# A change to a kernel

A Trainium2 kernel in raw Bass. Each change is traced through the code before it is run; then its result is given, and at the end why.

## The inputs

The reference program's inputs, by name, type and shape:

~~~text
x: float32 [100000, 128]
src: int32 [25000]
dst: int32 [25000]
edge_attr_16: float32 [25000, 16]
edge_attr_64: float32 [25000, 64]
L0_gnn_W: float32 [128, 256]
L0_gnn_b: float32 [128]
L1_gnn_Wl: float32 [128, 128]
L1_gnn_bl: float32 [128]
L1_gnn_Wr: float32 [128, 128]
L1_gnn_br: float32 [128]
L1_gnn_att: float32 [128]
L1_gnn_bias: float32 [128]
L2_gnn_W_sim: float32 [128, 64]
L2_gnn_b_sim: float32 [64]
L2_gnn_w_vec: float32 [64, 1]
L2_gnn_b_vec: float32 [1]
L2_gnn_W1: float32 [128, 64]
L2_gnn_b1: float32 [64]
L2_gnn_W2: float32 [64, 128]
L2_gnn_b2: float32 [128]
L3_gnn_global_state: float32 [64]
L3_gnn_msg_w1: float32 [256, 128]
L3_gnn_msg_b1: float32 [128]
L3_gnn_msg_w2: float32 [128, 128]
L3_gnn_msg_b2: float32 [128]
L3_gnn_upd_w1: float32 [320, 128]
L3_gnn_upd_b1: float32 [128]
L3_gnn_upd_w2: float32 [128, 128]
L3_gnn_upd_b2: float32 [128]
L3_gnn_ln_gamma: float32 [128]
L3_gnn_ln_beta: float32 [128]
~~~

## The kernel

This version passes the check below. Parts that the changes do not touch are left out, as marked.

~~~python
import concourse.bass as bass
from concourse import mybir
from contextlib import ExitStack
F32 = mybir.dt.float32
I32 = mybir.dt.int32
# ... lines 6 to 11 stand in the diff
G = K * P
H = 64
UNROLL = 4
EPS = 1e-5
BIG = 1e38
NOWHERE = 1 << 20
ATT_SLOPE = 0.2
OUT_SLOPE = 0.01
def round_up(n, m):
    return -(-n // m) * m
class Tally:
# ... lines 23 to 36 left out
def dma_steps(eng, body, tallies, steps, first, last):
    for t in range(first):
        body(t, t % UNROLL)
    with eng.Fori(first, last - UNROLL + 1, UNROLL) as i:
# ... lines 41 to 44 left out
    for tally in tallies:
        tally.leave((last - first) // UNROLL)
    for t in range(last, steps):
# ... lines 48 to 58 left out
def tiles(buf):
    return [buf[:, k * P:(k + 1) * P] for k in range(K)]
def build(nc, v, out):
    N = v["x"].shape[0]
    GROUPS = v["dst_windows"].shape[0]
    NODE_GROUPS = -(-N // G)
    ctx = ExitStack()
    with ctx:
        def sb(name, shape, dt=F32):
            return ctx.enter_context(nc.sbuf_tensor(name, shape, dt))
        def sem(name):
            return ctx.enter_context(nc.semaphore(name))
        def pair(name):
            return [sem(f"{name}_even"), sem(f"{name}_odd")]
        def dram(name, shape):
            return nc.dram_tensor(name, shape, F32, kind="Internal").ap()
        tables = [dram(f"state_{n}", (N, D)) for n in (1, 2, 3)]
        dst1_turned = dram("dst1_turned", (GROUPS, P, G))
        dst3 = dram("dst_state_3", (GROUPS * G, D))
        edge_x = [dram(f"x_at_{n}", (GROUPS * 2 * P, G // 2)) for n in ("src", "dst")]
        readout = dram("readout", (N + 2 * G, D))
# ... lines 80 to 82 left out
        arena = sb("arena", [P, RING * G])
        bank = [ctx.enter_context(nc.psum_tensor(f"bank{i}", [P, G], F32)) for i in range(8)]
        class Rings:
            def __init__(self):
                self.used = 0
            def __call__(self, n):
                at = [arena[:, (self.used + i) * G:(self.used + i + 1) * G] for i in range(n)]
                self.used += n
                assert self.used <= RING - 4
                return at
        restart = [arena[:, i * G:(i + 1) * G] for i in range(RING - 4, RING)]
        ident = sb("ident", [P, P])
        one = sb("one", [1, 1])
        half_neg = sb("half_neg", [P, 3 * K])
        w = {}
        for name in ("Wl", "Wr", "Wlr", "W_self", "W_nbr", "Wlin", "att_relu", "att_lin", "msg1x", "msg2",
                     "upd1x", "upd1a", "upd2"):
# ... lines 100 to 107 stand in the diff
            col[name] = sb("c_" + name, [P, 1])
# ... lines 109 to 115 stand in the diff
        for name in ("gamma", "beta"):
            wide[name] = sb("n_" + name, [P, G])
        src_index = sb("src_index", [P, GROUPS * K], I32)
        dst_index = sb("dst_index", [P, GROUPS * K], I32)
        src_value = sb("src_value", [P, GROUPS * K])
        spare_row = sb("spare_row", [P, K])
        earlier = sb("earlier", [P, K, G])
        put_first, put_last = (sb(f"put_at_{n}", [P, GROUPS * K], I32) for n in ("first", "last"))
        index_now = [sb(f"index_now{i}", [P, 2 * K], I32) for i in range(2)]
        put_now = [sb(f"put_now{i}", [P, K], I32) for i in range(2)]
        add_now = [sb(f"add_now{i}", [P, K], I32) for i in range(4)]
        src_now = sb("src_now", [P, K])
        repeats = sb("repeats", [P, K])
        detour = sb("detour", [P, K])
        gate = [sb(f"gate{i}", [P, K]) for i in range(2)]
        stats = sb("stats", [P, 3 * K, 6])
        gap, spread, gap2, shift = (sb(n, [P, 3 * K]) for n in ("gap", "spread", "gap2", "shift"))
        root, inverse_root, square, product, factor = (
            sb(n, [P, 3 * K]) for n in ("root", "inverse_root", "square", "product", "factor"))
        mean2, var, rstd = ([sb(f"{n}{i}", [P, 3 * K]) for i in range(2)] for n in ("mean2", "var", "rstd"))
        max_run = [sb(f"max_run{i}", [P, G + 1]) for i in range(2)]
        def prepare():
            loads = sem("weights_loaded")
            idm = sem("identity_made")
            ready = sem("operands_ready")
            products = sem("products_ready")
            made = sem("prep_made")
            stored = sem("masks_stored")
            W0 = arena[:, 0:2 * P]
            used = [6 * G]
            def scratch(partitions, n):
                used[0] += n
                return arena[0:partitions, used[0] - n:used[0]]
            win_i = sb("windows", [GROUPS, G + 2], I32)
# ... lines 150 to 156 stand in the diff
            src_i = sb("src_row_i", [GROUPS, G], I32)
            ones_wide = scratch(P, P)
            att_s = sb("att_s", [P, 2])
            raw_gamma, raw_beta = scratch(P, P), scratch(P, P)
            def as_col(a):
                return a.rearrange("(p a) -> p a", a=1)
            def as_row(a):
# ... lines 164 to 170 stand in the diff
                (w["upd1g"][:], v["L3_gnn_upd_w1"][2 * D:2 * D + H, :]), (w["upd2"][:], v["L3_gnn_upd_w2"]),
                (col["L0_b"][:], as_col(v["L0_gnn_b"])), (col["bl"][:], as_col(v["L1_gnn_bl"])),
                (col["br"][:], as_col(v["L1_gnn_br"])), (col["bias"][:], as_col(v["L1_gnn_bias"])),
                (col["att"][:], as_col(v["L1_gnn_att"])), (col["b_sim"][:], as_col(v["L2_gnn_b_sim"])),
                (col["b1"][:], as_col(v["L2_gnn_b1"])), (col["w_vec"][:], v["L2_gnn_w_vec"]),
                (col["b_vec"][:], as_row(v["L2_gnn_b_vec"]).to_broadcast([P, 1])),
                (col["glob"][:], as_col(v["L3_gnn_global_state"])), (col["msg_b1"][:], as_col(v["L3_gnn_msg_b1"])),
# ... lines 178 to 184 stand in the diff
                (win_i[:], v["dst_windows"]), (src_index[:], v["src_tiles"]), (dst_index[:], v["dst_tiles"]),
                (neighbour[0][:], v["dst_before_tiles"]), (neighbour[1][:], v["dst_next_tiles"]),
                (src_i[:], v["src_rows"]),
            ]
            with nc.Block() as block:
                @block.sync
                def _(sp):
                    for to, of in pieces:
                        sp.dma_start(to, of).then_inc(loads, 16)
                    sp.wait_ge(made, 2)
                    for m in mask_rows:
# ... lines 196 to 202 left out
                                       pattern=[[-1, P]], channel_multiplier=1).then_inc(idm, 1)
                    pool.iota(spare_row[:], pattern=[[P, K]], base=N, channel_multiplier=1,
                              allow_small_or_imprecise_dtypes=True)
                    pool.memset(earlier[:], 1.0).then_inc(idm, 1)
                    pool.wait_ge(idm, 3)
                    pool.affine_select(out=earlier[:], in_=earlier[:], compare_op=ALU.is_gt, fill=0.0, base=0,
                                       pattern=[[P, K], [-1, G]], channel_multiplier=1).then_inc(idm, 1)
                @block.vector
                def _(dve):
                    dve.memset(selector[:], 0.0)
# ... lines 213 to 218 stand in the diff
                        dve.memset(gate[i][:], 0.0)
                        dve.memset(max_run[i][:], 0.0)
                    for i in range(2):
                        dve.memset(mean2[i][:], 0.0)
                        dve.memset(var[i][:], 1.0)
                        dve.memset(rstd[i][:], 1.0)
                    dve.wait_ge(loads, 16 * len(pieces))
                    dve.wait_ge(idm, 4)
                    dve.drain()
                    for i in range(3):
                        dve.memset(selector[32 * i:32 * i + 1, :], 1.0)
                    dve.tensor_scalar(att_s[:, 0:1], col["att"][:], 1.0 - ATT_SLOPE, None, ALU.mult)
                    dve.tensor_scalar(att_s[:, 1:2], col["att"][:], ATT_SLOPE, None, ALU.mult).then_inc(ready, 1)
                    dve.drain()
                    dve.tensor_scalar(w["att_relu"][:], ones_wide[:], att_s[:, 0:1], None, ALU.mult)
                    dve.tensor_scalar(w["att_lin"][:], ones_wide[:], att_s[:, 1:2], None, ALU.mult)
                    dve.tensor_tensor(w["Wlr"][:], w["Wl"][:], w["Wr"][:], ALU.add)
                    dve.scalar_tensor_tensor(w["Wlin"][:], w["Wl"][:], OUT_SLOPE, ident[:], ALU.mult, ALU.add)
                    dve.tensor_tensor(col["bl_br"][:], col["bl"][:], col["br"][:], ALU.add)
                    dve.tensor_tensor(col["bl_bias"][:], col["bl"][:], col["bias"][:], ALU.add)
                    for k in range(K):
                        at = slice(k * P, (k + 1) * P)
# ... lines 241 to 246 stand in the diff
                    left = {n: bias_row.get(n, r.get(n)) for n in row}
                    for i in range(3):
                        for n in row:
                            dve.tensor_copy(part[n][i][:], left[n][:])
                        dve.drain()
                        for n in row:
                            for k in range(K):
                                at = slice(k * P, (k + 1) * P)
                                dve.tensor_copy(row[n][32 * i:32 * i + 32, at], part[n][i][32 * i:32 * i + 32, :])
                            if i < 2:
                                dve.tensor_tensor(rest[n][i][:], left[n][:], part[n][i][:], ALU.subtract)
                                left[n] = rest[n][i]
                        dve.drain()
# ... lines 260 to 264 left out
                    dve.drain()
                    dve.tensor_scalar(mask["restart"], mask["goes_on"], -1.0, BIG, ALU.add, ALU.mult)
                    dve.tensor_scalar(mask["restart_back"], mask["restart_back"], -1.0, BIG, ALU.add, ALU.mult)
                    dve.tensor_scalar(mask["is_first"], mask["goes_on"], -1.0, 1.0, ALU.mult,
                                      ALU.add).then_inc(made, 1)
                    for put, at_end in ((put_first, differs[0]), (put_last, differs[1])):
                        dve.scalar_tensor_tensor(put[:], dst_index[:], -float(NOWHERE), at_end[:], ALU.add, ALU.mult)
                    dve.drain()
# ... lines 273 to 277 left out
                    dve.drain()
                    dve.tensor_scalar(src_index[:], src_index[:], float(N - 1), None, ALU.min)
                    dve.wait_ge(products, 1)
                    dve.tensor_copy(w["W_nbr"][:], bank[1][:, 0:P])
                    dve.tensor_tensor(col["msg_c"][:], bank[2][:, 0:1], col["msg_b1"][:], ALU.add)
                    dve.tensor_tensor(col["upd_c_node"][:], bank[3][:, 0:1], col["upd_b1"][:], ALU.add)
                    dve.drain()
                    dve.scalar_tensor_tensor(w["W_self"][:], bank[0][:, 0:P], 1.0, w["W_nbr"][:], ALU.mult, ALU.subtract)
                    dve.tensor_tensor(col["upd_c_edge"][:], bank[4][:, 0:1], col["upd_c_node"][:], ALU.add)
                    dve.drain()
                    dve.tensor_tensor(w["W_self"][:], w["W_self"][:], ident[:], ALU.add)
                    dve.drain()
                @block.tensor
                def _(pe):
# ... lines 292 to 296 left out
                    pe.matmul(bank[4][:, 0:1], w["upd1a"][:], col["msg_b2"][:], start=True, stop=True).then_inc(products, 1)
# ... lines 298 to 311 left out
        def ln_stats(dve, buf, at):
            for k, tile in enumerate(tiles(buf)):
                dve.bn_stats(stats[:, at * K + k, :], tile)
        def ln_means(dve, n, u):
            dve.tensor_tensor(gap[:, 0:n], stats[:, 0:n, 1], stats[:, 0:n, 4], ALU.subtract)
            dve.scalar_tensor_tensor(spread[:, 0:n], stats[:, 0:n, 2], D * EPS, stats[:, 0:n, 5], ALU.add, ALU.add)
            dve.tensor_tensor(mean2[u % 2][:, 0:n], stats[:, 0:n, 1], stats[:, 0:n, 4], ALU.add)
        def ln_gap_squared(dve, n):
            dve.scalar_tensor_tensor(gap2[:, 0:n], gap[:, 0:n], 0.25, gap[:, 0:n], ALU.mult, ALU.mult)
        def ln_sum(dve, n, u):
            return dve.scalar_tensor_tensor(var[u % 2][:, 0:n], spread[:, 0:n], 1.0 / D, gap2[:, 0:n], ALU.mult,
                                            ALU.add)
        def ln_variance(dve, n, u):
            dve.drain()
            ln_means(dve, n, u)
            dve.drain()
            ln_gap_squared(dve, n)
            dve.drain()
# ... lines 330 to 332 left out
        def ln_root(act, n, u, root_ready):
            act.activation(root[:, 0:n], var[(u - 1) % 2][:, 0:n], ACT.Sqrt).then_inc(root_ready, 1)
        def ln_newton_1(dve, n, t, root_ready):
            dve.wait_ge(root_ready, t + 1)
            dve.reciprocal(inverse_root[:, 0:n], root[:, 0:n])
        def ln_newton_2(dve, n):
            dve.tensor_tensor(square[:, 0:n], inverse_root[:, 0:n], inverse_root[:, 0:n], ALU.mult)
        def ln_newton_3(dve, n, u):
            dve.tensor_tensor(product[:, 0:n], square[:, 0:n], var[(u - 1) % 2][:, 0:n], ALU.mult)
        def ln_newton_4(dve, n):
            dve.tensor_scalar(factor[:, 0:n], product[:, 0:n], -0.5, 1.5, ALU.mult, ALU.add)
        def ln_newton_5(dve, n, u):
            return dve.tensor_tensor(rstd[u % 2][:, 0:n], inverse_root[:, 0:n], factor[:, 0:n], ALU.mult)
        def ln_shift(dve, n, u, ago=2):
            made = dve.scalar_tensor_tensor(shift[:, 0:n], mean2[(u - ago) % 2][:, 0:n], -0.5,
                                            rstd[(u - ago + 1) % 2][:, 0:n], ALU.mult, ALU.mult)
            dve.drain()
            return made
        def ln_apply(eng, to, of, at, u, ago=2):
            for k in range(K):
                c = at * K + k
                last = eng.tensor_scalar(tiles(to)[k], tiles(of)[k], rstd[(u - ago + 1) % 2][:, c:c + 1],
                                         shift[:, c:c + 1], ALU.mult, ALU.add)
            return last
        def ln_apply_act(act, to, of, at, u, ago=2):
            for k in range(K):
                c = at * K + k
                last = act.activation(tiles(to)[k], tiles(of)[k], ACT.Identity, bias=shift[:, c:c + 1],
                                      scale=rstd[(u - ago + 1) % 2][:, c:c + 1])
            return last
        def turn(pe, to, of, width=D):
            for k in range(K):
                last = pe.transpose(to[0:width, k * P:(k + 1) * P], of[:, k * width:(k + 1) * width], ident[:])
            return last
        def natural_product(pe, to, turned, weight, bias_row):
            rows = weight.shape[0]
            pe.matmul(to[:], selector[:], bias_row[:], start=True, stop=False, skip_group_check=True)
            for k in range(K):
                last = pe.matmul(to[:, k * P:(k + 1) * P], turned[0:rows, k * P:(k + 1) * P], weight[:],
                                 start=False, stop=k == K - 1, skip_group_check=True)
            return last
        def engine_steps(name, *engines):
            return [sem(f"{name}_{e}_step") for e in engines or ("sp", "pool", "act", "dve", "pe")]
        def sp_program(sp, every, name, groups, loads, stores, steps, first_full, end_full):
            loaded = Tally(pair(f"{name}_loaded"), len(loads))
            stored = Tally(pair(f"{name}_stored"), len(stores))
            waited = sem(f"{name}_sp_waited")
# ... lines 380 to 385 left out
            def await_stores(u):
                if stores:
                    stored.wait(sp, (u - 1) % 2)
                    sp.sem_inc(waited, 1)
            def body(t, u):
                await_step(sp, t, every)
                sp.sem_inc(waited, 1)
# ... lines 393 to 411 left out
        def pool_program(pool, every, name, groups, gathers, scatter, steps, first_full, end_full, norms=0,
                         put=None, add_index=None):
            indexed = sem(f"{name}_index_copied")
            checked = sem(f"{name}_index_checked")
            powered = sem(f"{name}_powered")
# ... lines 417 to 434 left out
            def start_gathers(t, u):
                if isinstance(t, int) and not t + 2 < groups:
                    return
                for n, (ring, table, index) in enumerate(gathers):
                    for k in range(K):
                        at = n * K + k
# ... lines 441 to 503 left out
        def load_rows(table):
            return lambda buf, b: (buf, group_rows(table, b))
# ... lines 506 to 515 left out
        def pass_nodes_a():
            assert NODE_GROUPS == UNROLL * GROUPS
            new = Rings()
            at = new(2)
            halves = [(q, at[q // 2][:, q % 2 * G // 2:(q % 2 + 1) * G // 2]) for q in range(UNROLL)]
            x, x1, x2, y1 = (new(4) for _ in range(4))
# ... lines 522 to 525 left out
            sp_step, pool_step, act_step, dve_step, pe_step = every
            x1t_out, h_out = sem("na_x1_turned"), sem("na_h_done")
            rstd_ready, shift_ready = sem("na_rstd"), sem("na_shift")
            warm = sem("na_table_loaded")
            cleared, spare_cleared = sem("arena_cleared"), sem("spare_rows_cleared")
            indexed, checked = sem("na_index_copied"), sem("na_index_checked")
            gathered = Tally(pair("na_gathered"), 2)
            LAST = 7
            STEPS = NODE_GROUPS + LAST
            RANGE = full_range(NODE_GROUPS, LAST, 3)
            def place_half(quarter, step):
                q, buf = quarter
                return buf, edge_x[q // 2][bass.ds((step - q) * (2 * P // UNROLL) + q % 2 * P, P), :]
            with nc.Block() as block:
# ... lines 540 to 550 left out
                def _(pool):
# ... lines 552 to 572 left out
                    first, last = RANGE
# ... lines 574 to 586 left out
                def _(act):
                    act.sem_inc(act_step, 1)
                    def body(t, u):
# ... lines 590 to 592 left out
                        act.wait_ge(shift_ready, t + 1)
                        ln_apply_act(act, x2[(u - 6) % 4], y1[(u - 6) % 4], 1, u, 1)
                        act.wait_ge(h_out, t + 1)
                        act.activation(hr[u % 2], b_h[:], ACT.Relu, scale=1.0 - OUT_SLOPE).then_inc(act_step, 1)
                    act.wait_ge(cleared, 2)
                    act.activation(x1t[0], zeros, ACT.Copy).then_inc(warm, 1)
                    act.wait_ge(warm, 1)
                    steps_of(act, body, STEPS)
                @block.vector
                def _(dve):
                    dve.memset(arena[:, 0:RING // 2 * G], 0.0).then_inc(cleared, 1)
                    dve.sem_inc(dve_step, 1)
                    def body(t, u):
                        await_step(dve, t, every)
                        ln_stats(dve, x[u % 4], 0)
                        ln_stats(dve, y1[(u - 5) % 4], 1)
                        dve.drain()
                        ln_means(dve, 2 * K, u)
                        dve.wait_ge(rstd_ready, t + 1)
                        ln_shift(dve, 2 * K, u, 1).then_inc(shift_ready, 1)
                        ln_gap_squared(dve, 2 * K)
                        ln_apply(dve, x1[(u - 1) % 4], x[(u - 1) % 4], 0, u, 1)
                        dve.drain()
                        ln_sum(dve, 2 * K, u)
                        dve.tensor_tensor(y1[(u - 4) % 4], hr[(u - 1) % 2], b_lin[(u - 1) % 2][:],
                                          ALU.add).then_inc(dve_step, 1)
                    dve.wait_ge(cleared, 2)
                    steps_of(dve, body, STEPS)
                @block.tensor
                def _(pe):
                    pe.sem_inc(pe_step, 1)
                    def body(t, u):
                        await_step(pe, t, every)
                        turn(pe, b_x1t, x1[(u - 2) % 4]).then_inc(x1t_out, 1)
                        natural_product(pe, b_h, x1t[(u - 1) % 2], w["Wl"], row["xl_bias"]).then_inc(h_out, 1)
                        natural_product(pe, b_lin[u % 2], x1t[(u - 1) % 2], w["Wlin"],
                                        row["xl_bias_lin"]).then_inc(pe_step, 1)
                    pe.wait_ge(cleared, 2)
                    steps_of(pe, body, STEPS)
# ... lines 632 to 648 stand in the diff
                @block.sync
# ... lines 650 to 671 stand in the diff
                def _(act):
# ... lines 673 to 718 stand in the diff
                    pe.sem_inc(pe_step, 1)
                    def body(t, u):
                        await_step(pe, t, every)
                        turn(pe, b_readt, read[u % 4]).then_inc(readt_out, 1)
                        turn(pe, b_x3t, x3[(u - 6) % 4]).then_inc(x3t_out, 1)
                        pe.matmul(b_act1[0:H, :], w["W1"][:], readt[(u - 1) % 2], start=True,
# ... lines 725 to 731 stand in the diff
        def pass_l0():
            new = Rings()
            xs, xd, run, d1, d1t, yn, is_first = (new(4) for _ in range(7))
            xst, xdt, own, yt = (new(2) for _ in range(4))
            b_xs, b_xd, b_nbr, b_self, b_y, b_d1 = bank[0], bank[1], bank[2:4], bank[4], bank[5], bank[6]
            every = engine_steps("l0")
            sp_step, pool_step, act_step, dve_step, pe_step = every
            xs_out, xd_out, self_out, y_out, d1_out = (
                sem(f"l0_{n}") for n in ("src_turned", "dst_turned", "self_done", "sum_turned", "state_turned"))
            STEPS = GROUPS + 8
            RANGE = full_range(GROUPS, 8)
            with nc.Block() as block:
                @block.sync
                def _(sp):
                    sp_program(sp, every, "l0", GROUPS,
# ... lines 747 to 749 left out
                               [(8, d1t, from_end(load_turned(dst1_turned)))], STEPS, *RANGE)
                @block.gpsimd
                def _(pool):
                    pool_program(pool, every, "l0", GROUPS, [],
                                 (7, d1, tables[0]), STEPS, *RANGE, 1,
                                 put=lambda b: put_first[:, bass.ds((GROUPS - 1 - b) * K, K)])
                @block.scalar
                def _(act):
                    act.sem_inc(act_step, 1)
                    def body(t, u):
                        await_step(act, t, every)
                        act.wait_ge(xs_out, t + 1)
                        act.activation(xst[u % 2], b_xs[:], ACT.Copy)
                        act.wait_ge(xd_out, t + 1)
                        act.activation(xdt[u % 2], b_xd[:], ACT.Copy)
                        act.wait_ge(self_out, t + 1)
                        act.activation(own[u % 2], b_self[:], ACT.Identity, bias=col["L0_b"][:])
                        act.wait_ge(y_out, t + 1)
                        act.activation(yn[(u - 3) % 4], b_y[:], ACT.Copy).then_inc(act_step, 1)
                    steps_of(act, body, STEPS)
                @block.vector
                def _(dve):
                    dve.sem_inc(dve_step, 1)
                    def body(t, u):
# ... lines 774 to 778 left out
                        dve.drain()
# ... lines 780 to 784 left out
                        ln_variance(dve, K, u).then_inc(dve_step, 1)
# ... lines 786 to 800 left out
        def pass_l1():
            new = Rings()
# ... lines 803 to 806 left out
            at = new(6)
            weight = [at[0:3], at[3:6]]
            temp = new(3)
            at = new(6)
            below = [at[0:3], at[3:6]]
            b_xs, b_u, b_v, b_xl, b_own, b_logit, b_own_logit = (
                bank[0], bank[1], bank[2], bank[3], bank[4], bank[5:7], bank[7])
            every = engine_steps("l1")
            sp_step, pool_step, act_step, dve_step, pe_step = every
            xs_out, u_out, v_out, xl_out, own_out, own_logit_out, y_out, z_out, b0_free, v_free = (
                sem(f"l1_{n}") for n in ("src_turned", "u_done", "v_done", "xl_done", "own_done", "own_logit_done",
                                         "sum_turned", "z_turned", "src_copied", "v_used"))
            shift_ready = sem("l1_shift")
            STEPS = GROUPS + 11
            RANGE = full_range(GROUPS, 11)
            to_late = [(d1t[i], d1t_late[i]) for i in range(4)]
            with nc.Block() as block:
# ... lines 824 to 834 left out
                def _(act):
                    act.sem_inc(act_step, 1)
                    def body(t, u):
# ... lines 838 to 840 left out
                        act.activation(v_lin[u % 2], b_v[:], ACT.Identity, bias=col["bl_br"][:]).then_inc(v_free, 1)
                        act.wait_ge(xs_out, t + 1)
                        act.activation(xst[u % 4], b_xs[:], ACT.Copy).then_inc(b0_free, 1)
                        act.wait_ge(shift_ready, t + 1)
# ... lines 845 to 849 left out
                        for k in range(K):
                            act.activation(tiles(yn[(u - 7) % 4])[k], tiles(b_xs)[k], ACT.Copy,
                                           scale=inverse_z[(u - 1) % 2][:, k:k + 1])
# ... lines 853 to 859 left out
                        act.activation(own_logit[u % 2], b_own_logit[:], ACT.Copy).then_inc(act_step, 1)
                    steps_of(act, body, STEPS)
                @block.vector
                def _(dve):
# ... lines 864 to 872 left out
                    dve.memset(max_run[1][:], 0.0).then_inc(dve_step, 1)
                    def body(t, u):
# ... lines 875 to 878 left out
                        ln_shift(dve, K, u).then_inc(shift_ready, 1)
# ... lines 880 to 887 left out
                        dve.drain()
# ... lines 889 to 892 left out
                        dve.drain()
# ... lines 894 to 898 left out
                        dve.drain()
# ... lines 900 to 902 left out
                        dve.drain()
# ... lines 904 to 906 left out
                        ln_variance(dve, K, u).then_inc(dve_step, 1)
                    steps_of(dve, body, STEPS)
                @block.tensor
                def _(pe):
                    pe.sem_inc(pe_step, 1)
                    def product(to, parts):
                        for n, (weights, turned) in enumerate(parts):
                            last = pe.matmul(to[:], w[weights][:], turned, start=n == 0, stop=n == len(parts) - 1)
                        return last
                    def body(t, u):
                        await_step(pe, t, every)
                        product(b_v, (("Wlr", d1t[(u - 1) % 4]),)).then_inc(v_out, 1)
                        turn(pe, b_xs, xs[u % 4]).then_inc(xs_out, 1)
                        product(b_u, (("Wl", xst[(u - 1) % 4]), ("Wr", d1t[(u - 1) % 4]))).then_inc(u_out, 1)
                        pe.wait_ge(v_free, t + 1)
                        for k in range(K):
                            last = pe.matmul(b_v[:, k:k + 1], tiles(z_all[(u - 1) % 2])[k][0:1, :], one[:],
                                             start=True, stop=True)
                        last.then_inc(z_out, 1)
                        pe.wait_ge(b0_free, t + 1)
                        turn(pe, b_xs, yt[(u - 7) % 4]).then_inc(y_out, 1)
                        product(b_xl, (("Wl", xst[(u - 2) % 4]),)).then_inc(xl_out, 1)
                        product(b_own, (("Wl", d1t[(u - 2) % 4]),)).then_inc(own_out, 1)
# ... lines 930 to 934 left out
        def pass_l2():
            new = Rings()
            xd, xd_late, source, summed = (new(4) for _ in range(4))
            xdt, hidden, msg = (new(2) for _ in range(3))
            at = new(2 * K)
# ... lines 940 to 943 left out
            sp_step, pool_step, act_step, dve_step, pe_step = every
            xd_out, hidden_out, gate_out, sum_out = (
                sem(f"l2_{n}") for n in ("dst_turned", "hidden_done", "gate_done", "sum_done"))
            src_copied = sem("l2_src_copied")
            STEPS = GROUPS + 5
            RANGE = full_range(GROUPS, 5)
            with nc.Block() as block:
# ... lines 951 to 958 left out
                def _(act):
                    act.sem_inc(act_step, 1)
                    def body(t, u):
# ... lines 962 to 970 left out
                        act.activation(summed[(u - 4) % 4], b_sum[:], ACT.Copy).then_inc(act_step, 1)
                    steps_of(act, body, STEPS)
                @block.vector
                def _(dve):
                    dve.sem_inc(dve_step, 1)
                    def body(t, u):
# ... lines 977 to 983 left out
                        dve.drain()
# ... lines 985 to 987 left out
                        dve.drain()
                        for k in range(K):
                            dve.scalar_tensor_tensor(unused, same[u % 2][k], 1.0, earlier[:, k, :], ALU.mult,
                                                     ALU.mult, accum_out=repeats[:, k:k + 1])
                            dve.drain()
                        dve.tensor_scalar(repeats[:], repeats[:], 0.0, None, ALU.is_gt)
                        dve.tensor_tensor(detour[:], spare_row[:], src_now[:], ALU.subtract)
                        dve.drain()
                        dve.tensor_tensor(detour[:], detour[:], repeats[:], ALU.mult)
                        dve.drain()
                        dve.tensor_tensor(add_now[(u - 3) % 4][:], detour[:], src_now[:], ALU.add).then_inc(dve_step, 1)
                    dma_steps(dve, body, (), STEPS, *RANGE)
                @block.tensor
                def _(pe):
                    pe.sem_inc(pe_step, 1)
                    def body(t, u):
# ... lines 1004 to 1007 left out
                        for k in range(K):
                            last = pe.matmul(b_gate[:, k:k + 1], hidden[(u - 1) % 2][0:H, k * P:(k + 1) * P],
                                             col["w_vec"][:], start=True, stop=True)
                        last.then_inc(gate_out, 1)
                        for m in range(K):
                            for k in range(K):
                                last = pe.matmul(tiles(b_sum)[m], tiles(same[(u - 1) % 2][k])[m],
                                                 tiles(msg[(u - 1) % 2])[k], start=k == 0, stop=k == K - 1)
                        last.then_inc(sum_out, 1)
# ... lines 1017 to 1019 left out
        def pass_l3():
            new = Rings()
            xs, attr, d3, goes_on, d3_late, d3t, d3b, y4, y5, res = (new(4) for _ in range(10))
            xst, attrt, m1, total, degree, mean, h, n4 = (new(2) for _ in range(8))
            ones, scaled, count = (new(1)[0] for _ in range(3))
            b_xs, b_msg1, b_d3, b_msg, b_u, b_delta = bank[0], bank[1], bank[2], bank[3:5], bank[5], bank[6:8]
            every = engine_steps("l3")
            sp_step, pool_step, act_step, dve_step, pe_step = every
            xs_out, attr_out, attr_free, d3_out, m1_out, u_out = (
                sem(f"l3_{n}") for n in ("src_turned", "attr_turned", "attr_copied", "dst_turned", "msg1_done",
                                         "upd1_done"))
            shift_ready, root_ready, warm = sem("l3_shift"), sem("l3_root"), sem("l3_table_loaded")
            STEPS = GROUPS + 12
            RANGE = full_range(GROUPS, 12)
            with nc.Block() as block:
# ... lines 1035 to 1045 left out
                def _(act):
                    act.sem_inc(act_step, 1)
                    def body(t, u):
# ... lines 1049 to 1053 left out
                        act.activation(attrt[u % 2][0:H, :], b_msg1[0:H, :], ACT.Copy).then_inc(attr_free, 1)
# ... lines 1055 to 1060 left out
                        act.wait_ge(shift_ready, t + 1)
                        ln_apply_act(act, n4[(u - 8) % 2], y4[(u - 8) % 4], 0, u)
                        ln_apply_act(act, res[(u - 11) % 4], y5[(u - 11) % 4], 1, u).then_inc(act_step, 1)
                    act.activation(root[:], var[0][:], ACT.Sqrt).then_inc(warm, 1)
                    act.wait_ge(warm, 1)
                    steps_of(act, body, STEPS)
                @block.vector
                def _(dve):
                    dve.memset(ones, 1.0).then_inc(dve_step, 1)
                    def body(t, u):
# ... lines 1071 to 1075 left out
                        ln_shift(dve, 2 * K, u).then_inc(shift_ready, 1)
                        dve.tensor_tensor(y4[(u - 6) % 4], d3_late[(u - 6) % 4], b_delta[(u - 1) % 2][:], ALU.add)
                        dve.tensor_tensor(d3b[(u - 6) % 4], d3_late[(u - 6) % 4], wide["beta"][:], ALU.add)
                        ln_newton_1(dve, 2 * K, t, root_ready)
                        dve.drain()
                        dve.tensor_scalar(count, degree[u % 2], 1.0, None, ALU.max)
                        dve.tensor_tensor(scaled, n4[(u - 9) % 2], wide["gamma"][:], ALU.mult)
                        ln_newton_2(dve, 2 * K)
                        dve.drain()
# ... lines 1085 to 1087 left out
                        dve.drain()
                        ln_newton_4(dve, 2 * K)
                        dve.tensor_tensor(mean[u % 2], total[u % 2], count, ALU.mult)
                        dve.drain()
# ... lines 1092 to 1094 left out
                        ln_variance(dve, 2 * K, u).then_inc(dve_step, 1)
                    steps_of(dve, body, STEPS)
                @block.tensor
                def _(pe):
                    pe.sem_inc(pe_step, 1)
                    def body(t, u):
                        await_step(pe, t, every)
                        turn(pe, b_xs, xs[u % 4]).then_inc(xs_out, 1)
                        turn(pe, b_msg1, attr[u % 4], H).then_inc(attr_out, 1)
                        turn(pe, b_d3, d3[(u - 1) % 4]).then_inc(d3_out, 1)
                        pe.matmul(b_u[:], w["upd1x"][:], d3t[(u - 4) % 4], start=True, stop=False)
                        pe.matmul(b_u[:], w["upd1a"][:], mean[(u - 1) % 2], start=False, stop=True).then_inc(u_out, 1)
# ... lines 1107 to 1111 left out
                        natural_product(pe, b_delta[u % 2], h[(u - 1) % 2], w["upd2"],
                                        row["upd_b2"]).then_inc(pe_step, 1)
# ... lines 1114 to 1161 left out
~~~

## The check

Each version is built for the chip and then run in the instruction-level simulator with its race detector on. The run must end, and the outputs must be finite and agree with the reference within bounds. A version can fail by a data race, a semaphore race, a deadlock, NaN or inf, wrong values, a read of memory that it has not written, or a refusal by the build. The simulator fills memory that was never written with NaN and refuses most reads of bytes that still belong to an earlier tile.

## Change 1, to the kernel above

~~~diff
--- before.py
+++ after.py
@@ -6,6 +6,7 @@
 BF16 = mybir.dt.bfloat16
 ALU = mybir.AluOpType
 ACT = mybir.ActivationFunctionType
+AX = mybir.AxisListType
 P = 128
 D = 128
 K = 4
@@ -100,8 +101,9 @@
             w[name] = sb("w_" + name, [P, P])
         w["W_sim"] = sb("w_W_sim", [P, H])
         w["W1"] = sb("w_W1", [P, H])
-        for name in ("W2", "msg1e", "msg1g", "upd1g"):
+        for name in ("msg1e", "msg1g", "upd1g"):
             w[name] = sb("w_" + name, [H, P])
+        w["W2"] = sb("w_W2", [H + 1, P])
         col = {}
         for name in ("L0_b", "bl", "br", "bias", "b_vec", "msg_b1", "msg_b2", "upd_b1", "bl_br", "bl_bias",
                      "msg_c", "upd_c_node", "upd_c_edge", "att"):
@@ -109,7 +111,7 @@
         for name in ("b_sim", "b1", "glob", "w_vec"):
             col[name] = sb("c_" + name, [H, 1])
         row = {}
-        for name in ("xl_bias", "xl_bias_lin", "b2", "upd_b2"):
+        for name in ("xl_bias", "xl_bias_lin", "upd_b2"):
             row[name] = sb("r_" + name, [96, G], BF16)
         selector = sb("selector", [96, P], BF16)
         wide = {}
@@ -150,7 +152,8 @@
             neighbour = [sb(f"dst_{n}", [P, GROUPS * K], I32) for n in ("before", "next")]
             differs = [scratch(P, GROUPS * K) for i in range(2)]
             mask = {m: arena[0:GROUPS, (i + 1) * G:(i + 2) * G] for i, m in enumerate((*MASKS, "source"))}
-            r = {n: scratch(96, P) for n in ("bl", "bias", "b2", "upd_b2")}
+            r = {n: scratch(96, P) for n in ("bl", "bias", "upd_b2")}
+            row_mean = sb("row_mean", [P, 3])
             bias_row = {n: scratch(96, P) for n in ("xl_bias", "xl_bias_lin")}
             part = {n: [sb(f"part{i}_{n}", [96, P], BF16) for i in range(3)] for n in row}
             rest = {n: [scratch(96, P) for i in range(2)] for n in row}
@@ -164,7 +167,8 @@
                 return a.rearrange("(a p) -> a p", a=1)
             pieces = [
                 (W0, v["L0_gnn_W"]), (w["Wl"][:], v["L1_gnn_Wl"]), (w["Wr"][:], v["L1_gnn_Wr"]),
-                (w["W_sim"][:], v["L2_gnn_W_sim"]), (w["W1"][:], v["L2_gnn_W1"]), (w["W2"][:], v["L2_gnn_W2"]),
+                (w["W_sim"][:], v["L2_gnn_W_sim"]), (w["W1"][:], v["L2_gnn_W1"]), (w["W2"][0:H, :], v["L2_gnn_W2"]),
+                (w["W2"][H:H + 1, :], as_row(v["L2_gnn_b2"])),
                 (w["msg1x"][:], v["L3_gnn_msg_w1"][0:D, :]), (w["msg1e"][:], v["L3_gnn_msg_w1"][D:D + H, :]),
                 (w["msg1g"][:], v["L3_gnn_msg_w1"][D + H:D + 2 * H, :]), (w["msg2"][:], v["L3_gnn_msg_w2"]),
                 (w["upd1x"][:], v["L3_gnn_upd_w1"][0:D, :]), (w["upd1a"][:], v["L3_gnn_upd_w1"][D:2 * D, :]),
@@ -178,7 +182,6 @@
                 (col["msg_b2"][:], as_col(v["L3_gnn_msg_b2"])), (col["upd_b1"][:], as_col(v["L3_gnn_upd_b1"])),
                 (r["bl"][:], as_row(v["L1_gnn_bl"]).to_broadcast([96, P])),
                 (r["bias"][:], as_row(v["L1_gnn_bias"]).to_broadcast([96, P])),
-                (r["b2"][:], as_row(v["L2_gnn_b2"]).to_broadcast([96, P])),
                 (r["upd_b2"][:], as_row(v["L3_gnn_upd_b2"]).to_broadcast([96, P])),
                 (raw_gamma[:], as_row(v["L3_gnn_ln_gamma"]).to_broadcast([P, P])),
                 (raw_beta[:], as_row(v["L3_gnn_ln_beta"]).to_broadcast([P, P])),
@@ -213,6 +216,7 @@
                     dve.memset(ones_wide[:], 1.0)
                     dve.memset(half_neg[:], -0.5)
                     dve.memset(one[:], 1.0)
+                    dve.memset(row_mean[:], 0.0)
                     for b in bank:
                         dve.memset(b[:], 0.0)
                     for i in range(2):
@@ -241,6 +245,15 @@
                         dve.tensor_copy(wide["gamma"][:, at], raw_gamma[:])
                         dve.tensor_copy(wide["beta"][:, at], raw_beta[:])
                     dve.tensor_tensor(bias_row["xl_bias"][:], r["bl"][:], r["bias"][:], ALU.add)
+                    centred = ((w["W2"], H + 1), (w["upd2"], P), (r["upd_b2"], 96))
+                    for n, (weights, rows) in enumerate(centred):
+                        dve.tensor_reduce(row_mean[0:rows, n:n + 1], weights[0:rows, :], AX.X, ALU.add)
+                    dve.drain()
+                    dve.tensor_scalar(row_mean[:], row_mean[:], -1.0 / D, None, ALU.mult)
+                    dve.drain()
+                    for n, (weights, rows) in enumerate(centred):
+                        dve.tensor_scalar(weights[0:rows, :], weights[0:rows, :], row_mean[0:rows, n:n + 1], None,
+                                          ALU.add)
                     dve.drain()
                     dve.tensor_scalar(bias_row["xl_bias_lin"][:], bias_row["xl_bias"][:], OUT_SLOPE, None, ALU.mult)
                     dve.drain()
@@ -632,17 +645,28 @@
         def pass_nodes_b():
             new = Rings()
             read, x2, y2, x3, x3b, y4, y5, res = (new(4) for _ in range(8))
-            readt, act1, x3t, h3, n4 = (new(2) for _ in range(5))
-            scaled_n = new(1)[0]
-            b_readt, b_act1, b_prompt, b_x3t, b_u, b_delta = bank[0], bank[1], bank[2:4], bank[4], bank[5], bank[6:8]
+            readt, act1, x3t, h3 = (new(2) for _ in range(4))
+            n4, scaled_n = (new(1)[0] for _ in range(2))
+            b_readt, b_act1, b_prompt, b_small, b_x3t, b_u, b_delta = (
+                bank[0], bank[1], bank[2], bank[3], bank[4], bank[5], bank[6:8])
+            C = 3 * K
+            used = [0]
+            def small(n):
+                used[0] += n
+                return b_small[:, used[0] - n:used[0]]
+            stats_p = small(C * 6).rearrange("p (c s) -> p c s", s=6)
+            gap_p, gap2_p, inverse_p = (small(C) for _ in range(3))
+            mean2_p = [small(K) for _ in range(2)]
+            gamma_p = small(P)
+            HALF = K // 2
             every = engine_steps("nb")
             sp_step, pool_step, act_step, dve_step, pe_step = every
             readt_out, act1_out, x3t_out, u_out = (
                 sem(f"nb_{n}") for n in ("readout_turned", "prompt1_done", "x3_turned", "upd1_done"))
-            shift_ready, scaled, summed, x3_read, root_ready, warm, waited = (
-                sem(f"nb_{n}") for n in ("shift", "scaled", "summed", "x3_read", "root", "table_loaded",
-                                         "pool_waited"))
-            LAST = 16
+            shift_ready, normed, scaled, half_scaled, x3_read, prompt_read, var_ready, root_ready, warm, waited = (
+                sem(f"nb_{n}") for n in ("shift", "normed", "scaled", "half_scaled", "x3_read", "prompt_read", "var",
+                                         "root", "table_loaded", "pool_waited"))
+            LAST = 15
             STEPS = NODE_GROUPS + LAST
             RANGE = full_range(NODE_GROUPS, LAST, 3)
             with nc.Block() as block:
@@ -650,22 +674,28 @@
                 def _(sp):
                     sp_program(sp, every, "nb", NODE_GROUPS,
                                [(0, read, load_rows(readout)), (3, x2, load_rows(tables[1]))],
-                               [(6, x3, load_rows(tables[2])), (16, res, load_rows(out))], STEPS, *RANGE)
+                               [(6, x3, load_rows(tables[2])), (15, res, load_rows(out))], STEPS, *RANGE)
                 @block.gpsimd
                 def _(pool):
                     pool.sem_inc(pool_step, 1)
                     def body(t, u):
                         await_step(pool, t, every)
-                        pool.tensor_tensor(scaled_n, n4[(u - 12) % 2], wide["gamma"][:], ALU.mult).then_inc(scaled, 1)
-                        pool.wait_ge(scaled, t + 1)
-                        pool.tensor_tensor(y5[(u - 12) % 4], scaled_n, x3b[(u - 12) % 4],
-                                           ALU.add).then_inc(summed, 1)
-                        pool.wait_ge(shift_ready, t + 1)
+                        pool.tensor_tensor(x3b[(u - 8) % 4], x3[(u - 8) % 4], wide["beta"][:], ALU.add)
+                        for k in range(HALF, K):
+                            last = pool.tensor_scalar(tiles(n4)[k], tiles(y4[(u - 11) % 4])[k],
+                                                      rstd[(u - 1) % 2][:, K + k:K + k + 1], None, ALU.mult)
+                        last.then_inc(normed, 1)
+                        pool.wait_ge(normed, t + 1)
+                        pool.tensor_tensor(scaled_n[:, HALF * P:], n4[:, HALF * P:], wide["gamma"][:, HALF * P:],
+                                           ALU.mult).then_inc(scaled, 1)
                         pool.wait_ge(x3_read, t + 1)
                         pool.sem_inc(waited, 1)
-                        ln_apply(pool, x3[(u - 5) % 4], y2[(u - 5) % 4], 0, u)
-                        pool.wait_ge(summed, t + 1)
-                        pool.tensor_tensor(x3b[(u - 8) % 4], x3[(u - 8) % 4], wide["beta"][:],
+                        for k in range(HALF, K):
+                            pool.tensor_scalar(tiles(x3[(u - 5) % 4])[k], tiles(y2[(u - 5) % 4])[k],
+                                               rstd[(u - 1) % 2][:, k:k + 1], None, ALU.mult)
+                        pool.wait_ge(half_scaled, t + 1)
+                        pool.wait_ge(scaled, t + 1)
+                        pool.tensor_tensor(y5[(u - 11) % 4], scaled_n, x3b[(u - 11) % 4],
                                            ALU.add).then_inc(pool_step, 1)
                     steps_of(pool, body, STEPS)
                 @block.scalar
@@ -673,46 +703,78 @@
                     act.sem_inc(act_step, 1)
                     def body(t, u):
                         await_step(act, t, every)
-                        ln_root(act, 3 * K, u, root_ready)
-                        act.wait_ge(shift_ready, t + 1)
-                        ln_apply_act(act, n4[(u - 11) % 2], y4[(u - 11) % 4], 1, u)
                         act.wait_ge(readt_out, t + 1)
                         act.activation(readt[u % 2], b_readt[:], ACT.Copy)
                         act.wait_ge(x3t_out, t + 1)
                         act.activation(x3t[u % 2], b_x3t[:], ACT.Copy)
+                        act.wait_ge(var_ready, t + 1)
+                        act.activation(root[:], var[0][:], ACT.Sqrt).then_inc(root_ready, 1)
+                        act.wait_ge(x3_read, t + 1)
+                        for k in range(HALF):
+                            act.activation(tiles(x3[(u - 5) % 4])[k], tiles(y2[(u - 5) % 4])[k], ACT.Copy,
+                                           scale=rstd[(u - 1) % 2][:, k:k + 1])
                         act.wait_ge(act1_out, t + 1)
                         act.activation(act1[u % 2][0:H, :], b_act1[0:H, :], ACT.Relu, bias=col["b1"][:])
                         act.wait_ge(u_out, t + 1)
                         act.activation(h3[u % 2], b_u[:], ACT.Relu, bias=col["upd_c_node"][:])
-                        ln_apply_act(act, res[(u - 15) % 4], y5[(u - 15) % 4], 2, u).then_inc(act_step, 1)
-                    act.activation(root[:], var[0][:], ACT.Sqrt).then_inc(warm, 1)
+                        act.wait_ge(shift_ready, t + 1)
+                        for k in range(K):
+                            c = 2 * K + k
+                            last = act.activation(tiles(res[(u - 14) % 4])[k], tiles(y5[(u - 14) % 4])[k],
+                                                  ACT.Identity, bias=shift[:, k:k + 1],
+                                                  scale=rstd[(u - 1) % 2][:, c:c + 1])
+                        last.then_inc(act_step, 1)
+                    act.activation(inverse_root[:], var[1][:], ACT.Sqrt).then_inc(warm, 1)
                     act.wait_ge(warm, 1)
                     steps_of(act, body, STEPS)
                 @block.vector
                 def _(dve):
+                    dve.memset(b_small[:, 0:used[0] - P], 1.0)
+                    dve.memset(gap[:], 0.0)
+                    dve.memset(spread[:], 1.0)
+                    dve.tensor_copy(gamma_p, wide["gamma"][:, 0:P])
+                    for i in range(2):
+                        dve.memset(act1[i][H:H + 1, :], 1.0)
+                    dve.drain()
                     dve.sem_inc(dve_step, 1)
+                    def stat(buf, at):
+                        for k, tile in enumerate(tiles(buf)):
+                            dve.bn_stats(stats_p[:, at * K + k, :], tile)
                     def body(t, u):
                         await_step(dve, t, every)
-                        ln_shift(dve, 3 * K, u).then_inc(shift_ready, 1)
-                        dve.scalar_tensor_tensor(y2[(u - 3) % 4], x2[(u - 3) % 4], 2.0, b_prompt[(u - 1) % 2][:],
-                                                 ALU.mult, ALU.add)
+                        dve.scalar_tensor_tensor(y2[(u - 3) % 4], x2[(u - 3) % 4], 2.0, b_prompt[:],
+                                                 ALU.mult, ALU.add).then_inc(prompt_read, 1)
+                        dve.scalar_tensor_tensor(gap2_p, gap_p, 0.25, gap[:], ALU.mult, ALU.mult)
                         dve.tensor_tensor(y4[(u - 9) % 4], x3[(u - 9) % 4], b_delta[(u - 1) % 2][:],
                                           ALU.add).then_inc(x3_read, 1)
-                        ln_newton_1(dve, 3 * K, t, root_ready)
-                        ln_stats(dve, y5[(u - 13) % 4], 2)
-                        dve.drain()
-                        ln_newton_2(dve, 3 * K)
-                        ln_stats(dve, y2[(u - 3) % 4], 0)
-                        ln_stats(dve, y4[(u - 9) % 4], 1)
-                        dve.drain()
-                        ln_newton_3(dve, 3 * K, u)
-                        ln_means(dve, 3 * K, u)
-                        dve.drain()
-                        ln_newton_4(dve, 3 * K)
-                        ln_gap_squared(dve, 3 * K)
-                        dve.drain()
-                        ln_newton_5(dve, 3 * K, u)
-                        ln_sum(dve, 3 * K, u).then_inc(dve_step, 1)
+                        dve.drain()
+                        dve.scalar_tensor_tensor(var[0][:], spread[:], 1.0 / D, gap2_p, ALU.mult,
+                                                 ALU.add).then_inc(var_ready, 1)
+                        dve.scalar_tensor_tensor(shift[:, 0:K], mean2_p[u % 2], -0.5,
+                                                 rstd[(u - 1) % 2][:, 2 * K:C], ALU.mult,
+                                                 ALU.mult).then_inc(shift_ready, 1)
+                        for k in range(HALF):
+                            last = dve.scalar_tensor_tensor(
+                                tiles(scaled_n)[k], tiles(y4[(u - 11) % 4])[k], rstd[(u - 1) % 2][:, K + k:K + k + 1],
+                                gamma_p, ALU.mult, ALU.mult)
+                        last.then_inc(half_scaled, 1)
+                        stat(y5[(u - 12) % 4], 2)
+                        dve.wait_ge(root_ready, t + 1)
+                        dve.reciprocal(inverse_p, root[:])
+                        stat(y2[(u - 3) % 4], 0)
+                        dve.drain()
+                        dve.tensor_tensor(product[:], var[0][:], inverse_p, ALU.mult)
+                        stat(y4[(u - 9) % 4], 1)
+                        dve.drain()
+                        dve.scalar_tensor_tensor(factor[:], product[:], -0.5, inverse_p, ALU.mult, ALU.mult)
+                        dve.tensor_copy(stats[:], stats_p)
+                        dve.drain()
+                        dve.tensor_tensor(gap_p, stats_p[:, :, 1], stats[:, :, 4], ALU.subtract)
+                        dve.tensor_tensor(gap[:], stats_p[:, :, 1], stats[:, :, 4], ALU.subtract)
+                        dve.scalar_tensor_tensor(spread[:], stats_p[:, :, 2], D * EPS, stats[:, :, 5], ALU.add, ALU.add)
+                        dve.tensor_tensor(mean2_p[u % 2], stats_p[:, 2 * K:C, 1], stats[:, 2 * K:C, 4], ALU.add)
+                        dve.scalar_tensor_tensor(rstd[u % 2][:, 0:C], factor[:], 1.5, inverse_p, ALU.add,
+                                                 ALU.mult).then_inc(dve_step, 1)
                     steps_of(dve, body, STEPS)
                 @block.tensor
                 def _(pe):
@@ -725,7 +787,10 @@
                                   stop=True).then_inc(act1_out, 1)
                         pe.matmul(b_u[:], w["upd1x"][:], x3t[(u - 1) % 2], start=True,
                                   stop=True).then_inc(u_out, 1)
-                        natural_product(pe, b_prompt[u % 2], act1[(u - 1) % 2], w["W2"], row["b2"])
+                        pe.wait_ge(prompt_read, t + 1)
+                        for k in range(K):
+                            pe.matmul(b_prompt[:, k * P:(k + 1) * P], act1[(u - 1) % 2][0:H + 1, k * P:(k + 1) * P],
+                                      w["W2"][:], start=True, stop=True)
                         natural_product(pe, b_delta[u % 2], h3[(u - 1) % 2], w["upd2"],
                                         row["upd_b2"]).then_inc(pe_step, 1)
                     steps_of(pe, body, STEPS)
~~~

### Trace

1. The diff, hunk by hunk.
 - `AX` is added.
 - `w["W2"]` becomes [65, 128]. Row 64 is loaded from `L2_gnn_b2`, and `row["b2"]`, `r["b2"]` and that piece go.
 - `row_mean` [128, 3] is allocated and cleared. Then the rows of `W2`, `upd2` and `r["upd_b2"]` are centred.
 - `pass_nodes_b`: `n4` is single, `b_prompt` is only bank 2, and bank 3 becomes `b_small`. LAST goes from 16 to 15 and the `res` store from 16 to 15.
 - Semaphores `normed`, `half_scaled`, `prompt_read` and `var_ready` come, and `summed` goes.
 - The Pool, ACT and DVE bodies are rewritten. PE waits on `prompt_read` and does four 65-row products.

2. Preparation. Who writes row 64 of `W2`? The piece `(w["W2"][H:H + 1, :], as_row(...))` does, and the wait `16 * len(pieces)` follows the list length. `row_mean` is cleared before the drain that follows the loads wait. Then come reduce, drain, scale, drain, add, drain, so every same-engine read-after-write is separated. `r["upd_b2"]` is centred before `left` splits it into bf16 parts. Each centring operand starts at partition 0 and is fp32. SBUF shrinks: `row["b2"]` took 1024 bytes and its three parts 768, against 12 bytes of `row_mean`. The argument order of `tensor_reduce` cannot be tested from other lines; (out, in, axis, op) is plausible.

3. Is centring algebraically valid? `natural_product` gives out[n, d] = sum of turned[h, n]·W[h, d], so removing each weight row's mean over d removes the output's mean. In `pass_l3`, `y4` still goes through `ln_apply_act` with a shift, so a constant per row cancels. In nodes b, `x3` now uses only `rstd`. That needs `y2 = 2*x2 + prompt` to have mean zero, and the prompt is centred. In nodes a, `x2` comes from `ln_apply_act` with no gamma. Rows rewritten by pass l1 depend on partly omitted lines; its `ln_shift(...).then_inc(shift_ready, 1)` suggests normalised rows. Then `y4 = x3 + delta` also has mean zero. `y5` has gamma and beta, and keeps its shift. No contradiction is printed.

4. PSUM layout: 72 + 36 + 8 + 128 = 244 columns of 512. Clearing `used[0] - P` = 116 columns covers all but `gamma_p`, which is copied. The Trainium skill's PSUM page says a VectorE instruction may take one tensor input from PSUM. Checked: `gap_p` with `gap`, `spread` with `gap2_p`, `mean2_p` with `rstd`, `y4` with `gamma_p`, `var` with `inverse_p`, `product` with `inverse_p`, `stats_p` with `stats`, `factor` with `inverse_p`. Each has one. All writes there are fp32. Only DVE touches bank 3 in this block; Pool's operands are all SBUF.

5. Indices. At step t, `gap`, `spread` and `mean2_p[u % 2]` come from stats of step t. At t+1 they give `var[0]` and `rstd[(t+1) % 2]`. At t+2 that is read as `rstd[(u - 1) % 2]`, and `mean2_p[u % 2]` has the right parity. So stats of `y2[u-3]`, `y4[u-9]`, `y5[u-12]` serve u-5, u-11, u-14, exactly the indices used. For group 0: x3 is made at step 5, stored at 6, turned at 6; delta is made at 8, y4 at 9, y5 at 11, res at 14, stored at 15. The last group N-1 stores at N+14, and STEPS = N+15.
 Ring reuse: y5 slots 11, 12, 13, 14 are distinct. x3b is written at u-8 and read at u-11, and u-12's slot was read a step earlier. x3 writes slot u-5 = u-9 only after `x3_read`, awaited by both Pool and ACT.

6. DVE hazards within a step. `gap_p` and `gap` of the previous step are read after `await_step(dve, t, every)`, whose list holds `dve_step`; the increment is on `rstd`, the last instruction of a strict FIFO. `gap2_p` to `var`: a drain between. `y2`, `y4` to their stats: drained. `inverse_p` to `product`: drained. `product` to `factor`: drained. `stats_p` to `stats`, `stats` to `gap`, and `factor` to `rstd`: drained. The result inv·(1.5 − 0.5·var·inv²) is the Newton formula.

7. Pool and the split tensors. Does Pool read `n4` before it is complete? `pool.wait_ge(normed, t + 1)` covers it; only columns 256:512 of `n4` are used. `scaled_n` 0:256 is from DVE, with `half_scaled` awaited; 256:512 is from Pool, with `scaled` awaited. DVE rewrites its half next step only after `pool_step`, which y5 increments. Pool's x3 writes precede y5; each Q7 is FIFO, and y5's completion needs all eight cores, so `pool_step` implies x3 landed. ACT's x3 half precedes `act_step` in its FIFO.

8. ACT. `root` is written after `var_ready` and read by DVE after `root_ready`. `var[0]` is overwritten only after `act_step`. The warm-up now reads `var[1]` and writes `inverse_root`, neither of which DVE touches here, so it cannot collide with the first `var[0]`. `shift[:, 0:K]` is written before `shift_ready` and rewritten only after `act_step`.

9. PE. Is the single prompt bank overwritten while y2 reads it? `pe.wait_ge(prompt_read, t + 1)` closes that. Its result reaches next step's DVE through `pe_step` on the later product. Four `start=True, stop=True` products clear only bits, and the columns are disjoint, so data stay. Row 64 of `act1` is set to 1.0 and drained before `dve.sem_inc(dve_step, 1)`; ACT writes only rows 0:64. The 65-row operands agree in partitions.

10. Deadlock? Early PE products wait only on the step. DVE gives `prompt_read`, `x3_read`, `var_ready`, `shift_ready` and `half_scaled` before it waits for `root_ready`. ACT needs `readt_out`, `x3t_out` and `var_ready` before root. Pool waits only for its own counts, `x3_read` and `half_scaled`. No cycle appears. Each count rises once per step, and `await_step` keeps engines within it.

11. First-step values: `gap_p` 1, `gap` 0 and `spread` 1 give var 1/128; later variances include EPS. Ring positions through `h3` are unchanged, 42 slots against 43, so stale values are the arena data as before. `act1` row 64 no longer holds leftovers.

12. Weighed up: no fault is found. The riskiest new access is PE's write of the single bank 2 against y2's read, closed by `pe.wait_ge(prompt_read, t + 1)`. What remains is the mean-zero premise for rows from pass l1 and the reduce call's form. The forecast is a pass.

Verdict before the run: it passes the check (chance of passing: 80 in 100).

### Result

The version passed the check. It also gave the right result on a Trainium2 chip.

## Why change 1 passed

A near version failed with a data race:

~~~text
PsumBankConflict: PSUM bank conflict (core 0): Activation READ(bank3) and the earlier DVE WRITE(bank3) both use PSUM bank 3, partitions 0-31, and nothing orders them: the earlier instruction is DVE instruction #7589 and engine Activation is only synchronized with DVE instructions through #7584.
Prior Instruction I-8342 : DVE BNStats out=[dt.float32@bank3_set+54:[[512, 128], [1, 6]]] in=[dt.float32@arena_set+12416:[[40448, 128], [1, 128]]] 
Current Instruction I-8152 : ACT Activation wait:S[nb_var]>=R[Activation_tmp_8140] out=[dt.float32@bank3_set+108:[[512, 128], [1, 12]]] in=[dt.float32@bank3_set+96:[[512, 128], [1, 12]], 0, 1, 0] func=ActivationFunctionType.Sqrt  update:S[nb_root]++1
~~~

From that version to this one (the hunks that bear on the fault; 2 others are left out):

~~~diff
--- before.py
+++ after.py
@@ -656,5 +656,5 @@
                 return b_small[:, used[0] - n:used[0]]
             stats_p = small(C * 6).rearrange("p (c s) -> p c s", s=6)
-            gap_p, gap2_p, var_p, root_p, part1, part2 = (small(C) for _ in range(6))
+            gap_p, gap2_p, inverse_p = (small(C) for _ in range(3))
             mean2_p = [small(K) for _ in range(2)]
             gamma_p = small(P)
@@ -709,5 +709,5 @@
                         act.activation(x3t[u % 2], b_x3t[:], ACT.Copy)
                         act.wait_ge(var_ready, t + 1)
-                        act.activation(root_p, var_p, ACT.Sqrt).then_inc(root_ready, 1)
+                        act.activation(root[:], var[0][:], ACT.Sqrt).then_inc(root_ready, 1)
                         act.wait_ge(x3_read, t + 1)
                         for k in range(HALF):
@@ -749,5 +749,5 @@
                                           ALU.add).then_inc(x3_read, 1)
                         dve.drain()
-                        dve.scalar_tensor_tensor(var_p, spread[:], 1.0 / D, gap2_p, ALU.mult,
+                        dve.scalar_tensor_tensor(var[0][:], spread[:], 1.0 / D, gap2_p, ALU.mult,
                                                  ALU.add).then_inc(var_ready, 1)
                         dve.scalar_tensor_tensor(shift[:, 0:K], mean2_p[u % 2], -0.5,
@@ -761,11 +761,11 @@
                         stat(y5[(u - 12) % 4], 2)
                         dve.wait_ge(root_ready, t + 1)
-                        dve.reciprocal(inverse_root[:], root_p)
+                        dve.reciprocal(inverse_p, root[:])
                         stat(y2[(u - 3) % 4], 0)
                         dve.drain()
-                        dve.tensor_tensor(part1, var_p, inverse_root[:], ALU.mult)
+                        dve.tensor_tensor(product[:], var[0][:], inverse_p, ALU.mult)
                         stat(y4[(u - 9) % 4], 1)
                         dve.drain()
-                        dve.scalar_tensor_tensor(part2, part1, -0.5, inverse_root[:], ALU.mult, ALU.mult)
+                        dve.scalar_tensor_tensor(factor[:], product[:], -0.5, inverse_p, ALU.mult, ALU.mult)
                         dve.tensor_copy(stats[:], stats_p)
                         dve.drain()
~~~

The easiest place to break is bank 3, which now holds `b_small` and is written by DVE through the whole step. After raising `var_ready`, DVE computes the shift and two tiles of `scaled_n`, goes on to `stat(y5[(u - 12) % 4], 2)`, a run of `bn_stats` into bank 3, and only then waits for `root_ready`. ACT's square root runs in that window.

In the near version that instruction was `act.activation(root_p, var_p, ACT.Sqrt)`. Its operands are at bank3+96 and +108, which is 72 + 12 + 12 and 12 more. The message pairs its read with DVE's BNStats at bank3+54. Since 54 = 9·6, that is row 2·K + 1, the second tile of `stat(y5..., 2)`. `var_ready` orders ACT behind the variance only; that write is likely #7584, and #7589 is five instructions on.

The passing version uses `act.activation(root[:], var[0][:], ACT.Sqrt)`, both in SBUF, so in this block only DVE uses bank 3. The rule is in the message and in the Trainium skill's PSUM page: two engines on one bank and quadrant collide even at disjoint columns. `var_ready` and `root_ready` still order the SBUF values themselves.

The trace in hindsight. Steps 4 and 8 decide it together: "Only DVE touches bank 3 in this block", and the square root goes from `var[0]` to `root` under `var_ready` and `root_ready`. The trace did not spell out that ACT could have overlapped `bn_stats` had those operands stayed in bank 3. Recounts hold: 244 and 116 columns, 42 slots against 43, and the last store at N+14.

Step 3's premise that rows from pass l1 have mean zero rested on left-out lines, and step 2's argument order for `tensor_reduce` was a guess. The check and the chip run bear both out for the tested inputs.

To carry over. When small working tensors move into a PSUM bank that one engine keeps writing, check every other engine's operands by bank and quadrant. A semaphore on the value does not order the writer's later instructions into the same bank.
